# Causal attention gating a packed-weight feed-forward network, with residual add

A Trainium2 kernel in raw Bass, and a series of changes to it. Each change is traced through the code, then its result is given.

The kernel runs one instruction queue per engine over the batches: a first batch that also decodes the packed weights, a loop over pairs of batches, a last batch and a drain. Each batch has 11 steps. In a step the Tensor queue writes eight gate and up products into a ring of three PSUM banks, which ACT and Vector evacuate in turn, and adds earlier hidden chunks into the `y` banks. Two attention slots per step, listed in `AUX_SLOTS`, share the bank `aux`: scores, Exp, transposes, weighted sums and the next batch's transposed input. The previous batch's output is normalised, gated and added to `x` on ACT, Vector and Pool between these steps, while SP loads and stores. Counting semaphores order the queues against one another; most waits name the count that a particular batch, step and index must have reached.

## The inputs

The reference program's inputs, by name, type and shape:

~~~text
L0_attn_x: float32 [16, 512, 512]
L0_attn_Ws: float32 [512, 64]
L0_attn_Wa: float32 [512, 64]
L0_attn_Wo: float32 [512, 512]
L0_attn_bo: float32 [512]
L0_ffn_gate_up_packed: int32 [2816, 64]
L0_ffn_gate_up_scales: float16 [4, 2816]
L0_ffn_down_packed: int32 [512, 176]
L0_ffn_down_scales: float16 [11, 512]
~~~

## The kernel

This version passes the check below. Parts that the changes do not touch are left out, as marked.

~~~python
from contextlib import ExitStack
import concourse.bass as bass
from concourse import mybir
F32 = mybir.dt.float32
F32R = mybir.dt.float32r
F16 = mybir.dt.float16
BF16 = mybir.dt.bfloat16
U16 = mybir.dt.uint16
U32 = mybir.dt.int32
ALU = mybir.AluOpType
ACT = mybir.ActivationFunctionType
AX = mybir.AxisListType
AUX_SLOTS = [("SA", 0), ("V", 0), ("V", 1), ("E", 0), ("V", 2), ("E", 1), ("F", 0), ("V", 3), ("G", 0), ("F", 1),
             ("E", 2), ("G", 1), ("F", 2), ("E", 3), ("G", 2), ("T", 0), ("F", 3), ("T", 1), ("G", 3), ("T", 2),
             ("T", 3), None]
def gated_attention_ffn(nc, x, Ws, Wa, Wo, bo, gu_packed, gu_scales, down_packed, down_scales, out):
    BATCH, SEQ, HID = x.shape
    RANK = Ws.shape[1]
    INNER = gu_packed.shape[0] // 2
    P = 128
    TT = SEQ // P
    KT = HID // P
    STEPS = INNER // P
    UNITS = 2 * KT
    NU = UNITS * STEPS
    QSCALE = float(RANK) ** -0.5
    XSCALE = 1024.0
    LN_EPS, RMS_EPS = 1e-5, 1e-6
    NEG = -3.0e38
    WORDS = HID // 8
    DWORDS = INNER // 8
# ... lines 32 to 34 left out
    with ctx:
        def sb(name, shape, dt):
            return ctx.enter_context(nc.sbuf_tensor(name, shape, dt))
        def pb(name, shape, dt):
            return ctx.enter_context(nc.psum_tensor(name, shape, dt))
        def sem(name):
            return ctx.enter_context(nc.semaphore(name))
# ... lines 42 to 56 left out
        CONSTS = (-0.5, LN_EPS, 4.0 / HID, 4.0 * RMS_EPS)
# ... lines 58 to 93 left out
        def ring_slot(n):
            return n % 3 if n < NU - 1 else 1
        SLOTS_OF = [ring_slot(n) for n in range(NU)]
        def ring_before(n):
            m = n - 1
            while SLOTS_OF[m % NU] != SLOTS_OF[n]:
                m -= 1
            return m
# ... lines 102 to 106 left out
        CHUNK = (2 * KT + KT) * P
# ... lines 108 to 143 left out
        def wait(eng, s, value):
            if not isinstance(value, int) or value > 0:
                eng.wait_ge(s, value)
        def first_batch():
            return 0, 0, True, False, True
        def in_loop(pair, k):
            return 2 * pair + k, k % 2, True, True, True
        def last_batch():
            return BATCH - 1, (BATCH - 1) % 2, True, True, False
        def drain():
            return BATCH, BATCH % 2, False, True, False
        PAIRS = (BATCH - 2) // 2
        def run_batches(eng, iteration):
            iteration(*first_batch())
            with eng.Fori(0, PAIRS) as pair:
                iteration(*in_loop(pair, 1))
                iteration(*in_loop(pair, 2))
            iteration(*last_batch())
            iteration(*drain())
        def aux_slot(index, more):
            slot = AUX_SLOTS[index]
            return None if slot is None or (slot[0] == "T" and not more) else slot
        def h_slot(i):
            return i % STEPS % 3
        def is_first(b):
            return isinstance(b, int) and b == 0
        def stored_chunk(b, i):
            return i + 1 if is_first(b) and i + 1 < STEPS else None
        def valued_chunk(b, i):
            return i + 2 if is_first(b) and i + 2 < STEPS else None
# ... lines 174 to 176 left out
        def _(sp):
            sp.dma_start(xn[:, :, :], x_v[0]).then_inc(xin_loaded, 16)
            sp.dma_start(raw_gu, gu_scales).then_inc(d_scales, 16)
            sp.dma_start(raw_d, down_scales).then_inc(d_scales, 16)
            sp.dma_start(att[:, :, :], Wo.rearrange("(t p) h -> p t h", p=P)).then_inc(d_wo, 16)
            sp.dma_start(bias[:, :], bo.partition_broadcast(P)).then_inc(d_bo, 16)
            def iteration(b, par, work, prev, more):
                if more:
                    sp.wait_ge(ready["T"], 4 * b + 4)
                    sp.dma_start(xn[:, :, :], x_v[b + 1]).then_inc(xin_loaded, 16)
                if prev:
                    for t in range(TT):
                        wait(sp, add_done, 4 * (b - 1) + max(t - 1, 0))
                        sp.wait_ge(dlo_done, STEPS)
                        sp.dma_start(fin[:, 4 + t % 2, :], x_v[b - 1][:, t, :])\
                          .then_inc(xr_loaded[t % 2], 16)
                        if t >= 1:
                            sp.wait_ge(add_done, 4 * (b - 1) + t)
                            sp.dma_start(out_v[b - 1][:, t - 1, :], fin[:, t - 1, :])\
                              .then_inc(stored[t - 1], 16)
                    sp.wait_ge(add_done, 4 * (b - 1) + TT)
                    sp.dma_start(out_v[b - 1][:, TT - 1, :], fin[:, TT - 1, :])\
                      .then_inc(stored[TT - 1], 16)
            run_batches(sp, iteration)
            for t in range(TT):
                sp.wait_ge(stored[t], 16 * BATCH)
        @block.tensor
        def _(pe):
            pe.wait_ge(const_made, 5)
            pe.wait_ge(xn_done, 4)
            for k in range(KT):
                for t in range(TT):
                    last = nc.tensor.transpose(x0_bank[k][:, t * P:(t + 1) * P], xn[:, t, k * P:(k + 1) * P],
                                               ident[:, :])
                last.then_inc(ready["T"], 1)
            pe.wait_ge(d_scales, 32)
            for t in range(2 * STEPS):
                last = nc.tensor.transpose(ring[0][:, :].bitcast(F16)[:, t * KT:(t + 1) * KT],
                                           raw_gu[:, t * P:(t + 1) * P], ident16[0:KT, 0:KT])
            last.then_inc(scale_fill, 1)
            pe.wait_ge(scale_cast, 1)
            for k in range(KT):
                last = nc.tensor.transpose(ring[1][:, k * 16:k * 16 + STEPS], d32[:, k * P:(k + 1) * P],
                                           ident[0:STEPS, 0:STEPS])
            last.then_inc(scale_fill, 1)
            def transpose_gate_up(c, bank):
                pe.wait_ge(value_ready, c + 1)
                values = value16.bitcast(F16)
                for n in range(2 * KT):
                    last = nc.tensor.transpose(bank[:, :].bitcast(F16)[:, n * P:(n + 1) * P],
                                               values[:, n * P:(n + 1) * P], ident16[:, :])
                last.then_inc(gu_fill, 1)
            def transpose_down(c, bank):
                pe.wait_ge(w32_ready, c + 1)
                for k in range(KT):
                    last = nc.tensor.transpose(bank[:, k * P:(k + 1) * P], w32[:, k * P:(k + 1) * P], ident[:, :])
                last.then_inc(d_fill, 1)
            transpose_gate_up(0, ring[2])
            pe.wait_ge(d_wo, 16)
            for k in range(KT):
                pe.wait_ge(xtlo_done, 2 * k + 2)
                for t in range(KT):
                    last = nc.tensor.transpose(wo_bank[k][:, t * P:(t + 1) * P],
                                               att[:, t, k * P:(k + 1) * P], ident[:, :])
                last.then_inc(wo_fill, 1)
            transpose_down(0, aux)
            def iteration(b, par, work, prev, more):
                def unit(i, u):
                    n, k = UNITS * i + u, u % KT
                    m = ring_before(n)
                    wait(pe, act_evac if m % 2 == 0 else dve_evac, NU // 2 * b + (m - m % 2) // 2 + 1)
                    if i == 0 and u < KT:
                        pe.wait_ge(xtlo_done, 8 * b + 2 * u + 2)
# ... lines 250 to 253 left out
                    for part in range(2):
                        last = nc.tensor.matmul(ring[SLOTS_OF[n]][:, :], w_gu[:, k, o:o + P], x16[:, par, part, k, :],
                                                start=(part == 0), stop=(part == 1))
                    last.then_inc(unit_done, 1)
                def down(i, t):
                    if i < 2 and not prev:
# ... lines 260 to 269 left out
                    tt = slice(t * P, (t + 1) * P)
                    nc.tensor.matmul(y[t][:, :], h_hi[:, hs, tt], wd_hi[:, ii, :], start=(ii == 0), stop=False)
                    nc.tensor.matmul(y[t][:, :], h_lo[:, hs, tt], wd_hi[:, ii, :], start=False, stop=False)
                    nc.tensor.matmul(y[t][:, :], h_bf[:, hs, tt], wd_lo[:, ii, :], start=False,
                                     stop=(ii == STEPS - 1)).then_inc(down_done, 1)
                def aux_bank_free(index, after_chunk=True):
                    if after_chunk and index % 2 == 0 and (index == 0 or stored_chunk(b, index // 2) is not None)\
                            and is_first(b):
                        pe.wait_ge(dlo_done, index // 2 + 2)
                        return
                    index -= 1
                    while index >= 0 and aux_slot(index, more) is None:
                        index -= 1
                    kind, n = AUX_SLOTS[index] if index >= 0 else ("T", 3)
                    if kind == "T":
                        pe.wait_ge(xtlo_done, 8 * b + 2 * n + 2 + (8 if index >= 0 else 0))
                    elif kind == "SA":
                        pe.wait_ge(sa_lo, 2 * b + 2)
                    else:
                        pe.wait_ge({"V": vlo_done, "E": exp_done, "F": ptlo_done, "G": att_done}[kind], 4 * b + n + 1)
                def aux_work(index):
                    slot = aux_slot(index, more)
                    if slot is None:
                        yield
                        yield
                        return
                    kind, n = slot
                    aux_bank_free(index)
                    if is_first(b) and kind == "SA":
                        pe.wait_ge(wsa_done, 1)
                    if is_first(b) and kind == "V":
                        pe.wait_ge(wolo_done, KT)
                    if kind in ("SA", "V"):
                        products = []
                        for k in range(KT):
                            if kind == "SA":
                                pairs = ((wsa_hi, xt_hi), (wsa_hi, xt_lo), (wsa_lo, xt_hi))
                                products += [(w[:, k, :], v[:, k, :]) for w, v in pairs]
                            else:
                                tt = slice(n * P, (n + 1) * P)
                                pairs = ((xt_hi, wo_hi), (xt_lo, wo_hi), (xt_hi, wo_lo))
                                products += [(v[:, k, tt], w[:, k, :]) for v, w in pairs]
                        half = len(products) // 2
                        for m, (lhs, rhs) in enumerate(products):
                            if m == half:
                                yield
                            last = nc.tensor.matmul(aux[:, :], lhs, rhs, start=(m == 0), stop=(m == len(products) - 1))
                    elif kind == "E":
                        if n == 0:
                            pe.wait_ge(sa_lo, 2 * b + 2)
                        cols = max(2 * P, (n + 1) * P)
                        q = slice(n * P, (n + 1) * P)
                        for m, (s, a) in enumerate(((s_hi, a_hi), (s_hi, a_lo), (s_lo, a_hi))):
                            nc.tensor.matmul(aux[:, 0:cols], s[:, q], a[:, 0:cols], start=(m == 0), stop=False)
                        nc.tensor.matmul(aux[:, q], identb[:, :], maskb[:, :], start=False, stop=True)\
                            .then_inc(ready[kind], 1)
                        yield
                        yield
                        return
                    elif kind == "F":
                        pe.wait_ge(exp_done, 4 * b + n + 1)
                        for j in range(n + 1):
                            last = nc.tensor.transpose(aux[:, j * P:(j + 1) * P], prob[:, n % 2, j * P:(j + 1) * P],
                                                       ident[:, :])
                        last.then_inc(ready[kind], 1)
                        yield
                        yield
                        return
                    elif kind == "G":
                        pe.wait_ge(ptlo_done, 4 * b + n + 1)
                        if n == 0 or n == 3:
                            pe.wait_ge(vlo_done, 4 * b + n + 1)
                        products = []
                        for j in range(n + 1):
                            jj = slice(j * P, (j + 1) * P)
                            products += [(pt_hi[:, jj], v_hi[:, j, :]), (pt_lo[:, jj], v_hi[:, j, :]),
                                         (pt_hi[:, jj], v_lo[:, j, :])]
                        half = len(products) // 2
                        for m, (lhs, rhs) in enumerate(products):
                            if m == half:
                                yield
                            last = nc.tensor.matmul(aux[:, :], lhs, rhs, start=(m == 0), stop=(m == len(products) - 1))
                    else:
                        pe.wait_ge(xn_done, 4 * (b + 1) + 4)
                        for t in range(TT):
                            last = nc.tensor.transpose(aux[:, t * P:(t + 1) * P], xn[:, t, n * P:(n + 1) * P],
                                                       ident[:, :])
                        last.then_inc(ready[kind], 1)
                        yield
                        yield
                        return
                    last.then_inc(ready[kind], 1)
                    yield
                if not work:
                    for t in range(TT):
                        for i in range(2):
                            down(i, t)
                    return
                for i in range(STEPS):
                    first, second = aux_work(2 * i), aux_work(2 * i + 1)
                    if is_first(b):
                        c = stored_chunk(b, i)
                        unit(i, 0)
                        if c is not None:
                            if i:
                                aux_bank_free(2 * i, False)
                            else:
                                pe.wait_ge(dlo_done, 1)
                            transpose_gate_up(c, aux)
                        unit(i, 1)
                        down(i, 0)
                        if c is not None:
                            pe.wait_ge(gu_done, c + 1)
                            transpose_down(c, aux)
                        unit(i, 2)
                        down(i, 1)
# ... lines 386 to 415 left out
        def _(act):
# ... lines 417 to 420 left out
            def xt_high(B, par, k, bank):
                act.wait_ge(ready["T"], 4 * B + k + 1)
                if k == 0:
                    wait(act, ready["V"], 4 * B)
                nc.scalar.activation(xt_hi[:, k, :], bank[:, :], ACT.Copy).then_inc(xthi_done, 1)
                nc.scalar.activation(x16[:, par, 0, k, :], bank[:, :], ACT.Copy, scale=XSCALE).then_inc(xthi_done, 1)
# ... lines 427 to 433 left out
            def store_gate_up(c, bank):
                act.wait_ge(gu_fill, c + 1)
                dst = w_gu[:, :, :].rearrange("p k (t n) -> p t k n", t=2)[:, :, :, c * P:(c + 1) * P]
                src = bank[:, :].bitcast(F16).rearrange("p (t k n) -> p t k n", t=2, k=KT)
                nc.scalar.activation(dst, src, ACT.Copy).then_inc(gu_done, 1)
            def store_down(c, bank):
                act.wait_ge(d_fill, c + 1)
                nc.scalar.activation(wd_hi[:, c, :], bank[:, :], ACT.Copy).then_inc(dhi_done, 1)
# ... lines 442 to 455 left out
            def iteration(b, par, work, prev, more):
                def evac(i, u):
                    sp = (par + i) % 2
                    G = STEPS * b + i
                    if u == 0:
                        wait(act, m_done, G - 1)
                    elif u == 2:
                        wait(act, gsum, G)
                    elif u == 4:
                        wait(act, hlo_done, G - 1)
                        wait(act, hbf_done, G - 1)
                    else:
                        wait(act, usum, G)
                    act.wait_ge(unit_done, NU * b + UNITS * i + u + 1)
                    dst = acc[:, {0: sp, 2: 4, 4: 2 + sp, 6: 5}[u], :]
                    t = i if u < KT else STEPS + i
                    nc.scalar.activation(dst, ring[SLOTS_OF[UNITS * i + u]][:, :], ACT.Copy,
                                         scale=sc_gu[:, t, u % KT:u % KT + 1]).then_inc(act_evac, 1)
                def gate_tanh(i):
                    act.wait_ge(gsum, STEPS * b + i + 1)
                    wait(act, h_done, STEPS * b + i)
                    nc.scalar.activation(th[:, :], acc[:, (par + i) % 2, :], ACT.Tanh, scale=0.5)\
                        .then_inc(tanh_done, 1)
                def hidden_high(i):
                    act.wait_ge(h_done, STEPS * b + i)
                    wait(act, down_done, 44 * b + 4 * i - 8)
                    nc.scalar.activation(h_hi[:, h_slot(i - 1), :], acc[:, 2 + (par + i - 1) % 2, :], ACT.Copy)\
                        .then_inc(hhi_done, 1)
                def aux_read(index):
                    slot = aux_slot(index, more)
                    if slot is None:
                        return
                    kind, n = slot
                    if kind == "T":
                        xt_high(b + 1, 1 - par, n, aux)
                        return
                    if kind == "SA":
                        act.wait_ge(ready[kind], b + 1)
                        wait(act, ready["E"], 4 * b)
                        nc.scalar.activation(s_hi[:, :], aux[0:RANK, :], ACT.Copy).then_inc(sa_hi, 1)
                        nc.scalar.activation(a_hi[:, :], aux[RANK:2 * RANK, :], ACT.Copy).then_inc(sa_hi, 1)
                    elif kind == "V":
                        act.wait_ge(ready[kind], 4 * b + n + 1)
                        wait(act, ready["G"], 4 * b)
                        nc.scalar.activation(v_hi[:, n, :], aux[:, :], ACT.Copy).then_inc(vhi_done, 1)
                    elif kind == "E":
                        act.wait_ge(nb_done, 4 * b + n + 1)
                        wait(act, ready["F"], 4 * b + n - 1)
                        wait(act, rinv_done, 4 * b + n - 3)
                        cols = (n + 1) * P
                        nc.scalar.activation(prob[:, n % 2, 0:cols], aux[:, 0:cols], ACT.Exp,
                                             bias=nbias[:, n:n + 1], scale=QSCALE,
                                             accum_out=rsum[:, n:n + 1]).then_inc(exp_done, 1)
                    elif kind == "F":
                        act.wait_ge(ready[kind], 4 * b + n + 1)
                        wait(act, ready["G"], 4 * b + n)
                        cols = (n + 1) * P
                        nc.scalar.activation(pt_hi[:, 0:cols], aux[:, 0:cols], ACT.Copy).then_inc(pthi_done, 1)
                def copy_y(t):
                    act.wait_ge(down_done, 44 * b + t - 3 if work else 44 * b - 8 + 2 * t + 2)
                    wait(act, stored[t], 16 * (b - 1))
                    nc.scalar.activation(fin[:, t, :], y[t][:, :], ACT.Copy).then_inc(ycopy_done, 1)
                def sum_of_squares(t):
                    act.wait_ge(ycopy_done, 4 * (b - 1) + t + 1)
                    wait(act, sq_done, 4 * (b - 1) + t)
                    wait(act, msq_done, 8 * (b - 1))
                    nc.scalar.activation(junk[:, :], fin[:, t, :], ACT.Square, accum_out=ssq[:, t:t + 1])\
                        .then_inc(sq_done, 1)
                def silu_tanh(t):
                    act.wait_ge(r2_done, 4 * (b - 1) + t + 1)
                    wait(act, fb_done, 4 * (b - 1) + t)
                    nc.scalar.activation(fin[:, 6, :], fin[:, t, :], ACT.Tanh, scale=r2[:, t:t + 1])\
                        .then_inc(ytanh_done, 1)
                if not work:
                    hidden_high(0)
                    for t in range(TT + 1):
                        if t < TT:
                            copy_y(t)
                            sum_of_squares(t)
                        if t:
                            silu_tanh(t - 1)
                    return
                for i in range(STEPS):
                    if is_first(b):
                        evac(i, 0)
                        c = stored_chunk(b, i)
                        if c is not None:
                            store_gate_up(c, aux)
                            store_down(c, aux)
                        evac(i, 2)
                        if valued_chunk(b, i) is not None:
                            biased_codes(valued_chunk(b, i))
                        aux_read(2 * i)
                        evac(i, 4)
                        if i:
                            hidden_high(i)
                        gate_tanh(i)
                        evac(i, 6)
                        aux_read(2 * i + 1)
                        continue
                    evac(i, 0)
                    if prev and i == 2:
                        copy_y(2)
                    aux_read(2 * i)
                    evac(i, 2)
                    if prev:
                        if i == 1:
                            copy_y(0)
                        if i == 2:
                            copy_y(3)
                        if i in (3, 4, 5):
                            silu_tanh(i - 3)
                        if i == 7:
                            silu_tanh(3)
                    evac(i, 4)
                    if i or prev:
                        hidden_high(i)
                    aux_read(2 * i + 1)
                    gate_tanh(i)
                    evac(i, 6)
                    if prev:
                        if i == 1:
                            copy_y(1)
                        if i in (2, 3, 4, 5):
                            sum_of_squares(i - 2)
            run_batches(act, iteration)
        @block.vector
        def _(dve):
            def bn(B, t):
                dve.wait_ge(xin_loaded, 16 * (B + 1))
                wait(dve, aggr_done, 4 * B)
                nc.vector.bn_stats(stats[:, t, :], xn[:, t, :]).then_inc(bn_done, 1)
            def stats_complete(B):
                dve.wait_ge(bn_done, 4 * B + 4)
                wait(dve, xn_done, 4 * B)
                wait(dve, var_done, B)
            def aggregate(B):
                for t in range(TT):
                    nc.vector.bn_aggr(mv[:, t, :], stats[:, t, :]).then_inc(aggr_done, 1)
            def norm(B, t):
                if t == 0:
                    dve.wait_ge(rstd_done, B + 1)
                    dve.wait_ge(aggr_done, 4 * B + 4)
                nc.vector.tensor_scalar(xn[:, t, :], xn[:, t, :], mv[:, t, 0:1], rstd[:, t:t + 1], ALU.subtract,
                                        ALU.mult).then_inc(xn_done, 1)
            def xt_low(B, par, k, bank):
                dve.wait_ge(xthi_done, 8 * B + 2 * k + 2)
                nc.vector.tensor_tensor(xt_lo[:, k, :], bank[:, :], xt_hi[:, k, :].bitcast(F32), ALU.subtract)\
                    .then_inc(xtlo_done, 1)
                nc.vector.scalar_tensor_tensor(x16[:, par, 1, k, :], bank[:, :], XSCALE, x16[:, par, 0, k, :],
                                               ALU.mult, ALU.subtract).then_inc(xtlo_done, 1)
            links = [0]
            def link(instruction):
                links[0] += 1
                instruction.then_inc(dq, 1)
                dve.wait_ge(dq, links[0])
            def chunk_parts(c):
# ... lines 613 to 615 left out
                to_down = mag16[:, 8 * P:12 * P].rearrange("p (t w k) -> p t w k", t=KT, k=4)
                return (gu, to_gu), (down, to_down)
            def magnitude_codes(c):
                if c:
                    dve.wait_ge(value_ready, c)
                for src, dst in chunk_parts(c):
                    for k in range(4):
                        last = nc.vector.tensor_scalar(dst[:, :, :, k], src, 4 * k, 7, ALU.logical_shift_right,
                                                       ALU.bitwise_and)
                last.then_inc(codes, 1)
            def magnitudes(c):
                dve.wait_ge(codes, c + 1)
                dve.wait_ge(biased, c + 1)
                link(nc.vector.tensor_scalar(mag16, mag16, float(0x3800), float(0x7000), ALU.mult, ALU.min))
                link(nc.vector.tensor_tensor(value16, mag16, value16, ALU.min))
            def signs(c):
                for src, dst in chunk_parts(c):
                    for k in range(4):
                        last = nc.vector.tensor_scalar(dst[:, :, :, k], src, 12 - 4 * k, 0x8000,
                                                       ALU.logical_shift_left, ALU.bitwise_and)
                link(last)
# ... lines 637 to 646 left out
            def down_low(c, bank):
                dve.wait_ge(dhi_done, c + 1)
                nc.vector.tensor_tensor(wd_lo[:, c, :], bank[:, :], wd_hi[:, c, :].bitcast(F32), ALU.subtract)\
                    .then_inc(dlo_done, 1)
# ... lines 651 to 682 left out
            def wo_low(k):
                dve.wait_ge(wohi_done, k + 1)
                nc.vector.tensor_tensor(wo_lo[:, k, :], wo_bank[k][:, :], wo_hi[:, k, :].bitcast(F32),
                                        ALU.subtract).then_inc(wolo_done, 1)
# ... lines 687 to 694 left out
            def iteration(b, par, work, prev, more):
                def evac(i, u):
                    sp = (par + i) % 2
                    dve.wait_ge(act_evac, NU // 2 * b + KT * i + u // 2 + 1)
                    dve.wait_ge(unit_done, NU * b + UNITS * i + u + 1)
                    dst = acc[:, {1: sp, 3: 4, 5: 2 + sp, 7: 5}[u], :]
                    t = i if u < KT else STEPS + i
                    nc.vector.scalar_tensor_tensor(dst, ring[SLOTS_OF[UNITS * i + u]][:, :],
                                                   sc_gu[:, t, u % KT:u % KT + 1], dst, ALU.mult, ALU.add)\
                        .then_inc(dve_evac, 1)
                def hidden(i):
                    dst = acc[:, 2 + (par + i - 1) % 2, :]
                    dve.wait_ge(m_done, STEPS * b + i)
                    dve.wait_ge(tanh_done, STEPS * b + i)
                    nc.vector.scalar_tensor_tensor(dst, th[:, :], 1.0, dst, ALU.add, ALU.mult).then_inc(h_done, 1)
                    dve.wait_ge(h_done, STEPS * b + i)
                    wait(dve, down_done, 44 * b + 4 * i - 8)
                    nc.vector.tensor_copy(h_bf[:, h_slot(i - 1), :], dst).then_inc(hbf_done, 1)
                def aux_read(index):
                    slot = aux_slot(index, more)
                    if slot is None:
                        return
                    kind, n = slot
                    if kind == "T":
                        xt_low(b + 1, 1 - par, n, aux)
                    elif kind == "SA":
                        dve.wait_ge(sa_hi, 2 * b + 2)
                        for (hi, lo), rows in (((s_hi, s_lo), slice(0, RANK)), ((a_hi, a_lo), slice(RANK, 2 * RANK))):
                            nc.vector.tensor_tensor(lo[:, :], aux[rows, :], hi[:, :].bitcast(F32), ALU.subtract)\
                                .then_inc(sa_lo, 1)
                    elif kind == "V":
                        dve.wait_ge(vhi_done, 4 * b + n + 1)
                        nc.vector.tensor_tensor(v_lo[:, n, :], aux[:, :], v_hi[:, n, :].bitcast(F32), ALU.subtract)\
                            .then_inc(vlo_done, 1)
                    elif kind == "E":
                        dve.wait_ge(ready[kind], 4 * b + n + 1)
                        nc.vector.reduce_max(smax[:, n:n + 1], aux[:, 0:(n + 1) * P], AX.X).then_inc(max_done, 1)
                        dve.wait_ge(max_done, 4 * b + n + 1)
                        nc.vector.tensor_scalar(nbias[:, n:n + 1], smax[:, n:n + 1], -QSCALE, None, ALU.mult)\
                            .then_inc(nb_done, 1)
                    elif kind == "F":
                        dve.wait_ge(pthi_done, 4 * b + n + 1)
                        cols = (n + 1) * P
                        nc.vector.tensor_tensor(pt_lo[:, 0:cols], aux[:, 0:cols], pt_hi[:, 0:cols].bitcast(F32),
                                                ALU.subtract).then_inc(ptlo_done, 1)
                    else:
                        dve.wait_ge(exp_done, 4 * b + n + 1)
                        nc.vector.reciprocal(rinv[:, n:n + 1], rsum[:, n:n + 1]).then_inc(rinv_done, 1)
                        dve.wait_ge(rinv_done, 4 * b + n + 1)
                        dve.wait_ge(ready[kind], 4 * b + n + 1)
                        wait(dve, fa_done, 4 * (b - 1) + n + 1)
                        nc.vector.scalar_tensor_tensor(att[:, n, :], aux[:, :], rinv[:, n:n + 1], bias[:, :],
                                                       ALU.mult, ALU.add).then_inc(att_done, 1)
                def layer_norm_part(i):
                    if i == 4:
                        for t in range(TT):
                            bn(b + 1, t)
                        stats_complete(b + 1)
                        aggregate(b + 1)
                    if i == 6:
                        for t in range(TT):
                            norm(b + 1, t)
                def gated(t):
                    k = 4 * (b - 1) + t
                    dst = fin[:, t, :]
                    dve.wait_ge(ytanh_done, k + 1)
                    nc.vector.scalar_tensor_tensor(dst, dst, r2[:, t:t + 1], att[:, t, :], ALU.mult,
                                                   ALU.mult).then_inc(fa_done, 1)
                    dve.wait_ge(fa_done, k + 1)
                    nc.vector.scalar_tensor_tensor(dst, fin[:, 6, :], 1.0, dst, ALU.add, ALU.mult)\
                        .then_inc(fb_done, 1)
                if not work:
                    hidden(0)
                    for t in range(TT):
                        gated(t)
                    return
                for i in range(STEPS):
                    if is_first(b):
                        c = valued_chunk(b, i)
                        evac(i, 1)
                        if stored_chunk(b, i) is not None:
                            down_low(stored_chunk(b, i), aux)
                        if c is not None:
                            magnitude_codes(c)
                        evac(i, 3)
                        aux_read(2 * i)
                        if c is not None:
                            magnitudes(c)
                        if i:
                            hidden(i)
                        evac(i, 5)
                        if c is not None:
                            signs(c)
                        aux_read(2 * i + 1)
                        evac(i, 7)
                        if c is not None:
                            scaled_down(c)
                        layer_norm_part(i)
                        continue
                    evac(i, 1)
                    aux_read(2 * i)
                    if more and i == 6:
                        norm(b + 1, 2)
                        norm(b + 1, 3)
                    evac(i, 3)
                    if i or prev:
                        hidden(i)
                    evac(i, 5)
                    aux_read(2 * i + 1)
                    if more and i == 3:
                        stats_complete(b + 1)
                    evac(i, 7)
                    if more:
                        if i in (1, 2):
                            bn(b + 1, 2 * i - 2)
                            bn(b + 1, 2 * i - 1)
                        if i == 3:
                            aggregate(b + 1)
                        if i == 5:
                            norm(b + 1, 0)
                            norm(b + 1, 1)
                    if prev and i in (3, 4, 6, 8):
                        gated((3, 4, 6, 8).index(i))
            dve.wait_ge(d_bo, 16)
            run_batches(dve, iteration)
        @block.gpsimd
        def _(pool):
            nc.gpsimd.memset(ident[:, :], 0.0)
            nc.gpsimd.memset(ident16[:, :], 0.0)
            nc.gpsimd.memset(identb[:, :], 0.0)
            nc.gpsimd.memset(maskb[:, :], 0.0)
            for n, value in enumerate(CONSTS):
                last = nc.gpsimd.memset(const[:, n, :], value)
            last.then_inc(const_made, 1)
            pool.wait_ge(const_made, 1)
            for m in (ident, ident16, identb):
                nc.gpsimd.affine_select(out=m[:, :], in_=m[:, :], compare_op=ALU.not_equal, fill=1.0, base=0,
                                        pattern=[[-1, P]], channel_multiplier=1).then_inc(const_made, 1)
            nc.gpsimd.affine_select(out=maskb[:, :], in_=maskb[:, :], compare_op=ALU.is_ge, fill=NEG, base=0,
                                    pattern=[[-1, P]], channel_multiplier=1).then_inc(const_made, 1)
            def rstd_of(B):
                pool.wait_ge(aggr_done, 4 * B + 4)
                wait(pool, xn_done, 4 * B)
                nc.gpsimd.tensor_tensor(vare[:, :], mv[:, :, 1], const[:, 1, :], ALU.add)\
                    .then_inc(var_done, 1)
                pool.wait_ge(var_done, B + 1)
                nc.gpsimd.tensor_tensor(rstd[:, :], vare[:, :], const[:, 0, :], ALU.pow).then_inc(rstd_done, 1)
            rstd_of(0)
            def iteration(b, par, work, prev, more):
                def gate_sum(i):
                    pool.wait_ge(dve_evac, NU // 2 * b + KT * i + 2)
                    dst = acc[:, (par + i) % 2, :]
                    nc.gpsimd.tensor_tensor(dst, dst, acc[:, 4, :], ALU.add).then_inc(gsum, 1)
                def up_sum_and_product(i):
                    G = STEPS * b + i
                    sp = (par + i - 1) % 2
                    dst = acc[:, 2 + sp, :]
                    pool.wait_ge(dve_evac, NU // 2 * b + KT * i)
                    nc.gpsimd.tensor_tensor(dst, dst, acc[:, 5, :], ALU.add).then_inc(usum, 1)
                    pool.wait_ge(usum, G)
                    nc.gpsimd.tensor_tensor(dst, dst, acc[:, sp, :], ALU.mult).then_inc(m_done, 1)
                def hidden_low(i):
                    pool.wait_ge(hhi_done, STEPS * b + i)
                    s = h_slot(i - 1)
                    nc.gpsimd.tensor_tensor(h_lo[:, s, :], acc[:, 2 + (par + i - 1) % 2, :],
                                            h_hi[:, s, :].bitcast(F32), ALU.subtract).then_inc(hlo_done, 1)
                def rms(t):
                    k = 4 * (b - 1) + t
                    pool.wait_ge(sq_done, k + 1)
                    nc.gpsimd.tensor_tensor(msq[:, 0, t:t + 1], ssq[:, t:t + 1], const[:, 2, 0:1], ALU.mult)\
                        .then_inc(msq_done, 1)
                    pool.wait_ge(msq_done, 2 * k + 1)
                    nc.gpsimd.tensor_tensor(msq[:, 1, t:t + 1], msq[:, 0, t:t + 1], const[:, 3, 0:1], ALU.add)\
                        .then_inc(msq_done, 1)
                    pool.wait_ge(msq_done, 2 * k + 2)
                    nc.gpsimd.tensor_tensor(r2[:, t:t + 1], msq[:, 1, t:t + 1], const[:, 0, 0:1], ALU.pow)\
                        .then_inc(r2_done, 1)
                def add_x(t):
                    k = 4 * (b - 1) + t
                    pool.wait_ge(fb_done, k + 1)
                    pool.wait_ge(xr_loaded[t % 2], 16 * (2 * (b - 1) + t // 2 + 1))
                    dst = fin[:, t, :]
                    nc.gpsimd.tensor_tensor(dst, dst, fin[:, 4 + t % 2, :], ALU.add).then_inc(add_done, 1)
                if not work:
                    up_sum_and_product(0)
                    hidden_low(0)
                    for t in range(TT):
                        rms(t)
                        add_x(t)
                    return
                for i in range(STEPS):
                    if i or prev:
                        up_sum_and_product(i)
                    if more and i == (6 if is_first(b) else 4):
                        rstd_of(b + 1)
                    if prev and i in (3, 4, 5, 6):
                        rms(i - 3)
                    gate_sum(i)
                    if i or prev:
                        hidden_low(i)
                    if prev and i in (4, 5, 7, 9):
                        add_x((4, 5, 7, 9).index(i))
            run_batches(pool, iteration)
_INS = ['L0_attn_x', 'L0_attn_Ws', 'L0_attn_Wa', 'L0_attn_Wo', 'L0_attn_bo', 'L0_ffn_gate_up_packed',
        'L0_ffn_gate_up_scales', 'L0_ffn_down_packed', 'L0_ffn_down_scales']
def kernel(**inputs):
    import numpy as _np
    import concourse.bacc as _bacc
    from concourse import mybir as _mybir
    from concourse.bass_utils import run_bass_kernel_spmd as _run
    nc = _bacc.Bacc("TRN2", target_bir_lowering=False, num_devices=1)
    arrays, args = {}, []
    for name in _INS:
        a = _np.ascontiguousarray(inputs[name])
        arrays[f"in_{name}_dram"] = a
        args.append(nc.dram_tensor(f"in_{name}_dram", a.shape, _mybir.dt.from_np(a.dtype), kind="ExternalInput").ap())
    shape = arrays["in_L0_attn_x_dram"].shape
    out = nc.dram_tensor("out_0_dram", shape, _mybir.dt.from_np(_np.dtype("float32")), kind="ExternalOutput").ap()
    gated_attention_ffn(nc, *args, out)
    r = _run(nc, [arrays], core_ids=[0])
    return r.results[0]["out_0_dram"]
~~~

## The check

Each version is built for the chip and then run in the instruction-level simulator with its race detector on. The run must end, and the outputs must be finite and agree with the reference within bounds. A version can fail by a data race (a PSUM bank conflict among them), a semaphore race, a deadlock, NaN or inf, wrong values, a read of memory that it has not written, or a refusal by the build. The simulator fills memory that was never written with NaN and refuses most reads of bytes that still belong to an earlier tile.

## Change 1, to the kernel above

~~~diff
--- before.py
+++ after.py
@@ -321,13 +321,11 @@
                         q = slice(n * P, (n + 1) * P)
                         for m, (s, a) in enumerate(((s_hi, a_hi), (s_hi, a_lo), (s_lo, a_hi))):
                             nc.tensor.matmul(aux[:, 0:cols], s[:, q], a[:, 0:cols], start=(m == 0), stop=False)
-                        nc.tensor.matmul(aux[:, q], identb[:, :], maskb[:, :], start=False, stop=True)\
-                            .then_inc(ready[kind], 1)
                         yield
-                        yield
-                        return
+                        last = nc.tensor.matmul(aux[:, q], identb[:, :], maskb[:, :], start=False, stop=True)
                     elif kind == "F":
                         pe.wait_ge(exp_done, 4 * b + n + 1)
+                        yield
                         for j in range(n + 1):
                             last = nc.tensor.transpose(aux[:, j * P:(j + 1) * P], prob[:, n % 2, j * P:(j + 1) * P],
                                                        ident[:, :])
~~~

The change moves the mask matmul of an "E" slot and the transposes of an "F" slot from the first pull of `aux_work` to the second. Two things are to be checked: whether the "E" accumulation group in `aux` stays undisturbed between the two pulls, and whether an "F" slot, now with three yields, issues its transposes and raises `ready["F"]` within the pulls it gets.

`unit` matmuls write `ring` and `down` matmuls write `y`; `aux` is written by `aux_work` and by the chunk transposes before and in the first batch. After an `"E"` slot the next writer of `aux` passes `aux_bank_free`, which waits for `exp_done` 4b+n+1. That needs Exp, which needs `nb_done`, which follows a `reduce_max` waiting for `ready["E"]`. So neither a writer nor a reader enters the bank between the pulls. By the Trainium skill's PSUM page a start flag clears bits only in its own bank, so the `start=True` of a unit leaves the score bits set and the mask matmul adds to them. `last` then carries the shared increment.

An `"F"` generator stops at its first yield after the `exp_done` wait. The `"V"` and `"G"` arms keep their second half and increment between first and second yield, so each generator receives at least two pulls. The second one issues the transposes and `ready["F"]`; behind the second yield stand only a yield and a return. `prob[:, n % 2]` survives, since the Exp of n+2 waits for `ready["F"]` 4b+n+1. `aux_read` stands at the same place in ACT's and Vector's steps for every kind, and `ready["V"]` already rises in the second pull of even and odd slots, so the later increments hold back no evacuation that this pull needs.

Verdict: it passes the check.

Result: the version passed the check.

## Change 2, on top of change 1

~~~diff
--- before.py
+++ after.py
@@ -329,10 +329,6 @@
                         for j in range(n + 1):
                             last = nc.tensor.transpose(aux[:, j * P:(j + 1) * P], prob[:, n % 2, j * P:(j + 1) * P],
                                                        ident[:, :])
-                        last.then_inc(ready[kind], 1)
-                        yield
-                        yield
-                        return
                     elif kind == "G":
                         pe.wait_ge(ptlo_done, 4 * b + n + 1)
                         if n == 0 or n == 3:
@@ -348,14 +344,11 @@
                                 yield
                             last = nc.tensor.matmul(aux[:, :], lhs, rhs, start=(m == 0), stop=(m == len(products) - 1))
                     else:
+                        yield
                         pe.wait_ge(xn_done, 4 * (b + 1) + 4)
                         for t in range(TT):
                             last = nc.tensor.transpose(aux[:, t * P:(t + 1) * P], xn[:, t, n * P:(n + 1) * P],
                                                        ident[:, :])
-                        last.then_inc(ready[kind], 1)
-                        yield
-                        yield
-                        return
                     last.then_inc(ready[kind], 1)
                     yield
                 if not work:
@@ -554,28 +547,36 @@
                     evac(i, 0)
                     if prev and i == 2:
                         copy_y(2)
+                    if prev and i == 3:
+                        silu_tanh(0)
                     aux_read(2 * i)
+                    if prev and i == 2:
+                        copy_y(3)
                     evac(i, 2)
-                    if prev:
-                        if i == 1:
-                            copy_y(0)
-                        if i == 2:
-                            copy_y(3)
-                        if i in (3, 4, 5):
-                            silu_tanh(i - 3)
-                        if i == 7:
-                            silu_tanh(3)
+                    if prev and i == 2:
+                        sum_of_squares(0)
+                    if prev and i == 4:
+                        silu_tanh(2)
                     evac(i, 4)
                     if i or prev:
                         hidden_high(i)
+                    if prev and i == 2:
+                        sum_of_squares(1)
                     aux_read(2 * i + 1)
                     gate_tanh(i)
+                    if prev and i == 1:
+                        copy_y(0)
+                    if prev and i == 2:
+                        sum_of_squares(2)
                     evac(i, 6)
-                    if prev:
-                        if i == 1:
-                            copy_y(1)
-                        if i in (2, 3, 4, 5):
-                            sum_of_squares(i - 2)
+                    if prev and i == 1:
+                        copy_y(1)
+                    if prev and i == 2:
+                        sum_of_squares(3)
+                    if prev and i == 3:
+                        silu_tanh(1)
+                    if prev and i == 4:
+                        silu_tanh(3)
             run_batches(act, iteration)
         @block.vector
         def _(dve):
@@ -790,29 +791,42 @@
                         layer_norm_part(i)
                         continue
                     evac(i, 1)
+                    if more and i == 7:
+                        norm(b + 1, 3)
+                    if prev and i == 4:
+                        gated(1)
+                    if prev and i == 5:
+                        gated(3)
                     aux_read(2 * i)
+                    evac(i, 3)
                     if more and i == 6:
-                        norm(b + 1, 2)
-                        norm(b + 1, 3)
-                    evac(i, 3)
+                        norm(b + 1, 0)
+                    if more and i == 5:
+                        bn(b + 1, 2)
+                    if prev and i == 3:
+                        gated(0)
+                    if prev and i == 4:
+                        gated(2)
                     if i or prev:
                         hidden(i)
                     evac(i, 5)
+                    if more and i == 6:
+                        norm(b + 1, 1)
+                    if more and i == 4:
+                        bn(b + 1, 0)
+                    if more and i == 5:
+                        bn(b + 1, 3)
                     aux_read(2 * i + 1)
-                    if more and i == 3:
+                    if more and i == 5:
                         stats_complete(b + 1)
                     evac(i, 7)
                     if more:
-                        if i in (1, 2):
-                            bn(b + 1, 2 * i - 2)
-                            bn(b + 1, 2 * i - 1)
-                        if i == 3:
+                        if i == 4:
+                            bn(b + 1, 1)
+                        if i == 5:
                             aggregate(b + 1)
-                        if i == 5:
-                            norm(b + 1, 0)
-                            norm(b + 1, 1)
-                    if prev and i in (3, 4, 6, 8):
-                        gated((3, 4, 6, 8).index(i))
+                        if i == 6:
+                            norm(b + 1, 2)
             dve.wait_ge(d_bo, 16)
             run_batches(dve, iteration)
         @block.gpsimd
@@ -883,15 +897,26 @@
                 for i in range(STEPS):
                     if i or prev:
                         up_sum_and_product(i)
-                    if more and i == (6 if is_first(b) else 4):
+                    if more and i == 6:
                         rstd_of(b + 1)
-                    if prev and i in (3, 4, 5, 6):
-                        rms(i - 3)
+                    if prev and i == 3:
+                        rms(1)
+                    if prev and i == 4:
+                        add_x(1)
                     gate_sum(i)
+                    if prev and i == 2:
+                        rms(0)
+                    if prev and i == 3:
+                        rms(2)
+                        rms(3)
                     if i or prev:
                         hidden_low(i)
-                    if prev and i in (4, 5, 7, 9):
-                        add_x((4, 5, 7, 9).index(i))
+                    if prev and i == 3:
+                        add_x(0)
+                    if prev and i == 4:
+                        add_x(2)
+                    if prev and i == 5:
+                        add_x(3)
             run_batches(pool, iteration)
 _INS = ['L0_attn_x', 'L0_attn_Ws', 'L0_attn_Wa', 'L0_attn_Wo', 'L0_attn_bo', 'L0_ffn_gate_up_packed',
         'L0_ffn_gate_up_scales', 'L0_ffn_down_packed', 'L0_ffn_down_scales']
~~~

The change sends "F" and "T" slots through the shared tail of `aux_work`, with their transposes in the second pull, and reschedules the layer-norm and output steps on three queues. Two things are to be checked: whether `ready["F"]` and `ready["T"]` rise once per slot after the transposes, and whether the moved `bn`, `norm`, `silu_tanh`, `gated`, `rms` and `add_x` calls leave no circular wait.

The `"F"` arm waits on `exp_done`, yields and issues its transposes; the `"T"` arm yields, waits for `xn_done` and issues four. Neither keeps its own increment, so `last.then_inc(ready[kind], 1)` adds one on the final transpose, ahead of the second yield. For T0, slot 15, `aux_bank_free(15)` has waited for `att_done` 4b+3 from Vector's `aux_read(14)`, which is queued behind `norm(b + 1, 3)`.

All `sum_of_squares` calls of a later batch with work stand in step 2, so `rms(1)` ahead of `gate_sum(3)` needs nothing from it. The output chain runs forward: `silu_tanh(0)` after `evac(3, 0)`, `gated(0)` after `evac(3, 3)`, `silu_tanh(1)` after `evac(3, 6)`, `gated(1)` after `evac(4, 1)`, `silu_tanh(2)` after `evac(4, 2)`, `gated(2)` after `evac(4, 3)`, `silu_tanh(3)` after `evac(4, 6)`, `gated(3)` after `evac(5, 1)`. `add_x(1)` holds back `gate_sum(4)`, which `gated(1)` does not need.

Four `bn` calls precede `stats_complete` in step 5. `aggregate` ends that step and needs `gate_sum(5)`, ahead of `rstd_of` in Pool's step 6. `rstd_of` follows `up_sum_and_product(6)`, which waits for step 5's evacuations, so it can serve `norm(b + 1, 0)` after `evac(6, 3)`.

Verdict: it passes the check.

Result: the version passed the check.

## Change 3, on top of change 2

~~~diff
--- before.py
+++ after.py
@@ -321,14 +321,20 @@
                         q = slice(n * P, (n + 1) * P)
                         for m, (s, a) in enumerate(((s_hi, a_hi), (s_hi, a_lo), (s_lo, a_hi))):
                             nc.tensor.matmul(aux[:, 0:cols], s[:, q], a[:, 0:cols], start=(m == 0), stop=False)
+                        nc.tensor.matmul(aux[:, q], identb[:, :], maskb[:, :], start=False, stop=True)\
+                            .then_inc(ready[kind], 1)
                         yield
-                        last = nc.tensor.matmul(aux[:, q], identb[:, :], maskb[:, :], start=False, stop=True)
+                        yield
+                        return
                     elif kind == "F":
                         pe.wait_ge(exp_done, 4 * b + n + 1)
-                        yield
                         for j in range(n + 1):
                             last = nc.tensor.transpose(aux[:, j * P:(j + 1) * P], prob[:, n % 2, j * P:(j + 1) * P],
                                                        ident[:, :])
+                        last.then_inc(ready[kind], 1)
+                        yield
+                        yield
+                        return
                     elif kind == "G":
                         pe.wait_ge(ptlo_done, 4 * b + n + 1)
                         if n == 0 or n == 3:
~~~

The change puts all matmuls of an "E" slot and all transposes of an "F" slot back into the first pull of `aux_work`, leaving "T" in the second. Two things are to be checked: whether the `exp_done` wait of "F" holds back no unit that the Exp chain needs, and whether `ready["E"]` and `ready["F"]` are each raised once per slot.

In the version it starts from, `pe.wait_ge(exp_done, 4 * b + n + 1)` already stands ahead of the `"F"` arm's yield, so the wait stays in the first pull and only the transposes come forward. The Tensor queue has passed that count earlier. F0 at index 6 follows E1, and the bank wait before slot 6 asks for `exp_done` 4b+2, which covers F1 at index 9 too. The bank wait of slot 11 asks for 4b+3 after E2, ahead of F2 at index 12. The one before slot 14 asks for 4b+4 after E3, ahead of F3 at index 16. In the first batch, slots 6 and 14 make this wait in `aux_bank_free(2 * i, False)`. The `exp_done` wait therefore holds back no unit.

The `"E"` arm increments `ready` on its mask matmul and the `"F"` arm on its last transpose; the Trainium skill's TensorE page says matmuls complete in program order, so each increment covers the whole slot. Two yields and a return follow, so the second pull issues nothing and the shared increment is not reached: one per slot, as the 4b+n+1 waits count.

Verdict: it passes the check.

Result: the version passed the check.

## Change 4, on top of change 2

~~~diff
--- before.py
+++ after.py
@@ -909,13 +909,13 @@
                     if prev and i == 3:
                         rms(2)
                         rms(3)
+                    if prev and i == 4:
+                        add_x(2)
                     if i or prev:
                         hidden_low(i)
                     if prev and i == 3:
                         add_x(0)
                     if prev and i == 4:
-                        add_x(2)
-                    if prev and i == 5:
                         add_x(3)
             run_batches(pool, iteration)
 _INS = ['L0_attn_x', 'L0_attn_Ws', 'L0_attn_Wa', 'L0_attn_Wo', 'L0_attn_bo', 'L0_ffn_gate_up_packed',
~~~

The change moves `add_x(2)` ahead of `hidden_low(4)` on the Pool queue and `add_x(3)` from step 5 to the end of step 4. Two things are to be checked: whether `gated(3)`, issued after `evac(5, 1)`, can raise `fb_done` without Pool work queued behind `add_x(3)`, and whether `add_x(2)` can finish without the `hlo_done` that `hidden_low(4)` raises.

`add_x(3)` now ends Pool's step 4 and waits for `fb_done` 4(b-1)+4 from `gated(3)`. That call needs `evac(5, 1)` and `silu_tanh(3)`. `evac(5, 1)` needs ACT's `evac(5, 0)`, whose `m_done` 11b+4 comes from `up_sum_and_product(4)`. `silu_tanh(3)` follows `gate_tanh(4)`, served by `gate_sum(4)`, and `evac(4, 6)`, served by `usum` 11b+4; its `r2_done` comes from `rms(3)` in step 3. All of this is queued ahead of `add_x(3)`. What waits behind it, `up_sum_and_product(5)`, is first needed by `hidden(5)`, after `gated(3)` on Vector.

`add_x(2)` waits for `gated(2)`, which follows `evac(4, 3)` and `silu_tanh(2)`. ACT issues `silu_tanh(2)` after `evac(4, 2)`, whose `gsum` 11b+4 is `gate_sum(3)`. The `hlo_done` wait of `evac(4, 4)` is 11b+3, from `hidden_low(3)`; the 11b+4 of `hidden_low(4)` is first asked for on ACT by `evac(5, 4)`. SP loads the `x` rows for `add_x(2)` and `add_x(3)` after `add_x(0)` and `add_x(1)`, and the order of the four adds is unchanged.

Verdict: it passes the check.

Result: the version passed the check.
